# Two six-layer windowed-attention transformers around one linear-attention block

A Trainium2 kernel in Tile, and a series of changes to it. Each change is traced through the code, then its result is given.

The kernel keeps the residual `xo` and the working activations `xa` and `xf` in SBUF with features on partitions and the 2048 positions along the free axis. `ffn_module` runs six layers of 32-wide windowed attention over eight chunks of 256 positions, each layer followed by a gated feed-forward over four blocks of 512. Every stage is entered in `plan` under a step and a position, chunk c of layer l starting at step 32l + 4c, and `tc.manual_schedule()` emits the stages in that sorted order. PE does projections, scores, transposes and value products into one-bank PSUM tiles, ACT does squares, exponentials and Gelu, VectorE and Pool do the elementwise work, and DMAs on `nc.sync` load weights and rearrange heads. Dependencies and slot waits between tiles order the engines, so a tag's buffer count is enough if it covers the tiles live at once in the emitted order.

## The inputs

The reference program's inputs, by name, type and shape:

~~~text
L0_attn_x: float32 [1, 2048, 128]
L0_attn_norm1_g: float32 [128]
L0_attn_norm1_b: float32 [128]
L0_attn_qkv_w: float32 [384, 128]
L0_attn_proj_w: float32 [128, 128]
L0_attn_proj_b: float32 [128]
L0_attn_norm2_g: float32 [128]
L0_attn_norm2_b: float32 [128]
L0_attn_fc1_w: float32 [512, 128]
L0_attn_fc1_b: float32 [512]
L0_attn_fc2_w: float32 [128, 512]
L0_attn_fc2_b: float32 [128]
L0_ffn_Wqkv: float32 [6, 128, 3072]
L0_ffn_q_scale: float32 [6, 64]
L0_ffn_k_scale: float32 [6, 64]
L0_ffn_Wo: float32 [6, 1024, 128]
L0_ffn_ln_g: float32 [6, 128]
L0_ffn_ln_b: float32 [6, 128]
L0_ffn_W1: float32 [6, 128, 682]
L0_ffn_b1: float32 [6, 682]
L0_ffn_W2: float32 [6, 341, 128]
L0_ffn_b2: float32 [6, 128]
~~~

## The kernel

This version passes the check below.

~~~python
from contextlib import ExitStack
import concourse.bass as bass
import concourse.tile as tile
from concourse import mybir
from concourse._compat import with_exitstack
F32 = mybir.dt.float32
BF16 = mybir.dt.bfloat16
AF = mybir.ActivationFunctionType
ALU = mybir.AluOpType
AX = mybir.AxisListType
PSUM = bass.MemoryType.PSUM
P = 128
N = 2048
DEPTH = 6
HEADS = 16
DH = 64
INNER = HEADS * DH
WIN = 32
CH = 512
NCH = N // CH
AC = 256
NAC = N // AC
SQ = 64
SK = SQ + WIN
STEPS = 4
DI = 341
LASTI = DI - 2 * P
HID = 512
LN_EPS = 1e-5
@with_exitstack
def kernel_body(ctx: ExitStack, tc: tile.TileContext, a: dict, out: bass.AP):
    nc = tc.nc
    const = ctx.enter_context(tc.tile_pool(name="const", bufs=1))
    xo = const.tile([P, N], F32, name="xo")
    for c in range(NCH):
        nc.sync.dma_start(xo[:, c * CH : (c + 1) * CH], a["xT"][:, c * CH : (c + 1) * CH])
    rot = const.tile([P, 2, 3, AC], F32, name="rot")
    nc.sync.dma_start(rot.rearrange("p s r t -> p (s r t)"), a["rot"])
    qks = const.tile([P, DEPTH, 2, 2], F32, name="qks")
    nc.sync.dma_start(qks.rearrange("p l s h -> p (l s h)"), a["qks"])
    band = const.tile([P, 2, SK], BF16, name="band")
    nc.sync.dma_start(band, a["band"])
    ident_b = const.tile([P, P], BF16, name="ident_b")
    nc.sync.dma_start(ident_b, a["ident_b"])
    sq_consts = const.tile([P, 4, P], F32, name="sq_consts")
    nc.sync.dma_start(sq_consts, a["squares"])
    ident, hmask, sel_r, rot_m = (sq_consts[:, i, :] for i in range(4))
    sel = const.tile([P, 5, 32], F32, name="sel")
    nc.sync.dma_start(sel, a["sel"])
    lvec = const.tile([P, DEPTH, 9], F32, name="lvec")
    nc.sync.dma_start(lvec, a["lvec"])
    avec = const.tile([P, 10], F32, name="avec")
    nc.sync.dma_start(avec, a["avec"])
    mean_w = const.tile([P, P], F32, name="mean_w")
    nc.vector.memset(mean_w, 1.0 / P)
    eps_ln = const.tile([P, 1], F32, name="eps_ln")
    nc.vector.memset(eps_ln, LN_EPS)
    xa = const.tile([P, N + 1], F32, name="xa")
    xf = const.tile([P, N + 1], F32, name="xf")
    for t in (xa, xf):
        nc.gpsimd.memset(t[:, 0:1], 0.0)
    rnk = [const.tile([P, 2, P], F32, name=f"rnk{i}") for i in range(2)]
    for t in rnk:
        nc.gpsimd.memset(t, 0.0)
    def halves(t0, n):
        return ((slice(0, 64), slice(t0, t0 + n)), (slice(64, P), slice(t0 + 1, t0 + n + 1)))
    def mean_var(pool, ps, src, xc, nm):
        mean_ps = ps(f"mean_{nm}")
        nc.tensor.matmul(mean_ps, mean_w, src, start=True, stop=True)
        nc.vector.tensor_tensor(xc, src, mean_ps, ALU.subtract)
        sq = pool.tile([P, CH], F32, tag="lnsq", name=f"lnsq_{nm}", bufs=1)
        nc.scalar.activation(sq, xc, AF.Square)
        return sq
    def variances(sq, var):
        for j in range(4):
            nc.tensor.matmul(
                var[:, j : j + 1], sq[:, j * P : (j + 1) * P], mean_w[:, 0:1],
                start=True, stop=True,
            )
    def broadcast(ps, rstd, nm):
        rb = ps(f"rb_{nm}")
        for j in range(4):
            nc.tensor.matmul(
                rb[:, j * P : (j + 1) * P],
                rstd[:, j : j + 1].to_broadcast([P, P]),
                ident,
                start=True,
                stop=True,
            )
        return rb
    def layernorm(pool, ps, src, name, put):
        xc = pool.tile([P, N], F32, tag="xc", name=f"xc_{name}", bufs=1)
        var_ps = ps(f"var_{name}")
        for c in range(NCH):
            sq = mean_var(pool, ps, src(c), xc[:, c * CH : (c + 1) * CH], f"{name}_{c}")
            variances(sq, var_ps[:, 4 * c : 4 * c + 4])
        rstd = pool.tile([P, 4 * NCH], F32, tag="rstd", name=f"rstd_{name}", bufs=2)
        nc.scalar.activation(rstd, var_ps[:, 0 : 4 * NCH], AF.Sqrt, bias=eps_ln)
        nc.vector.reciprocal(rstd, rstd)
        for c in range(NCH):
            rb = broadcast(ps, rstd[:, 4 * c : 4 * c + 4], f"{name}_{c}")
            put(c, xc[:, c * CH : (c + 1) * CH], rb)
    def ffn_module(m, last):
        with ExitStack() as st:
            wp = st.enter_context(tc.tile_pool(name=f"w{m}", bufs=1))
            def load_qk(l, g):
                w = wp.tile([P, 4, P], F32, tag=f"wqk{g}", name=f"wqk{g}_{m}_{l}")
                nc.sync.dma_start(w, a["Wqk"][l].rearrange("p (g f) -> p g f", g=4)[:, g, :]
                                  .rearrange("p (u f) -> p u f", u=4))
                return w
            def load_v(l, j):
                w = wp.tile([P, CH], F32, tag=f"wv{j}", name=f"wv{j}_{m}_{l}")
                nc.sync.dma_start(w, a["Wv"][l, :, j * CH : (j + 1) * CH])
                return w
            def load_o(l):
                w = wp.tile([P, 8, P], F32, tag="wo", name=f"wo_{m}_{l}")
                nc.sync.dma_start(w, a["Wo"][l].rearrange("(c p) f -> p c f", p=P))
                return w
            def load_ffn(l):
                w1 = wp.tile([P, 2, DI], F32, tag="w1", name=f"w1_{m}_{l}")
                w2 = wp.tile([P, 3, P], F32, tag="w2", name=f"w2_{m}_{l}")
                nc.sync.dma_start(w1, a["W1"][l].rearrange("p (s f) -> p s f", s=2))
                nc.sync.dma_start(
                    w2[:, 0:2, :], a["W2"][l, 0 : 2 * P, :].rearrange("(c p) f -> p c f", p=P)
                )
                nc.sync.dma_start(w2[0:LASTI, 2, :], a["W2"][l, 2 * P : DI, :])
                return w1, w2
            wqk = [load_qk(0, g) for g in range(4)]
            wv = [load_v(0, j) for j in range(2)]
            wo = load_o(0)
            wf = load_ffn(0)
            with ExitStack() as ln:
                lp = ln.enter_context(tc.tile_pool(name=f"ln{m}", bufs=2))
                lps = ln.enter_context(tc.tile_pool(name=f"lps{m}", bufs=4, space=PSUM))
                def put(c, xc, rb):
                    for rows, cols in halves(c * CH, CH):
                        nc.vector.tensor_tensor(xa[rows, cols], xc[rows], rb[rows], ALU.mult)
                layernorm(
                    lp,
                    lambda nm: lps.tile([P, CH], F32, tag="s", name=nm),
                    lambda c: xo[:, c * CH : (c + 1) * CH],
                    f"o{m}",
                    put,
                )
            work = st.enter_context(tc.tile_pool(name=f"work{m}", bufs=2))
            ps_sim = st.enter_context(tc.tile_pool(name=f"ps_sim{m}", bufs=2, space=PSUM))
            ps_small = st.enter_context(tc.tile_pool(name=f"ps_small{m}", bufs=5, space=PSUM))
            ps_ss = st.enter_context(tc.tile_pool(name=f"ps_ss{m}", bufs=1, space=PSUM))
            def small(name):
                return ps_small.tile([P, CH], F32, tag="small", name=name)
            tabs = {}
            def tables(l, s):
                t = work.tile([P, 4, AC], F32, tag="tab", name=f"tab{s}_{m}_{l}", bufs=3)
                for i, (r, half) in enumerate(((0, 0), (1, 0), (2, 1), (0, 1))):
                    nc.gpsimd.tensor_scalar(
                        t[:, i, :], rot[:, s, r, :], qks[:, l, s, half : half + 1], None, ALU.mult
                    )
                tabs[l, s] = t
            chunks = {}
            def chunk(l, c):
                if (l, c) not in chunks:
                    chunks[l, c] = {"nm": f"{m}_{l}_{c}"}
                return chunks[l, c]
            def project(l, c, g, s):
                d = chunk(l, c)
                nm = f"{d['nm']}_{g}"
                qk = "qk"[s]
                if g % 2 == 0:
                    d[qk, g // 2] = work.tile(
                        [P, 2, 2, AC], F32, tag=f"ab{qk}", name=f"ab{qk}_{nm}", bufs=3
                    )
                xs = xa[:, c * AC : (c + 1) * AC]
                ps = small(f"p{s}_{nm}")
                ps3 = ps.rearrange("p (u t) -> p u t", u=2)
                for u in range(2):
                    nc.tensor.matmul(
                        ps3[:, u, :], wqk[g][:, 2 * s + u, :], xs, start=True, stop=True
                    )
                prod = work.tile([P, 2, 2, AC], F32, tag="prod", name=f"prod{s}_{nm}", bufs=2)
                nc.vector.tensor_tensor(
                    prod,
                    ps3.unsqueeze(2).to_broadcast([P, 2, 2, AC]),
                    tabs[l, s].rearrange("p (u v) t -> p u v t", u=2),
                    ALU.mult,
                )
                sq = work.tile([P, 2, AC], F32, tag="sq", name=f"sq{s}_{nm}", bufs=4)
                nc.scalar.activation(sq, ps3, AF.Square)
                d["sq", g, s] = sq
                nc.gpsimd.tensor_tensor(
                    d[qk, g // 2][:, :, g % 2, :], prod[:, 0], prod[:, 1], ALU.add
                )
                if c == NAC - 1 and s == 1 and l + 1 < DEPTH:
                    wqk[g] = load_qk(l + 1, g)
            def square_sums(l, c, g):
                d = chunk(l, c)
                if g == 0:
                    d["ss"] = ps_ss.tile([P, CH], F32, tag="ss", name=f"ss_{d['nm']}")
                for u in range(4):
                    nc.tensor.matmul(
                        d["ss"][32 * u : 32 * u + 32, 0:AC],
                        sel[:, g, :],
                        d["sq", g, u // 2][:, u % 2, :],
                        start=(g == 0), stop=(g == 3),
                    )
            def values_proj(l, c, i):
                d = chunk(l, c)
                t, j = divmod(i, 2)
                ti = 2 * c + t
                nm = f"{d['nm']}_{i}"
                if j == 0:
                    d["v", t] = work.tile([P, INNER], F32, tag="v", name=f"v_{nm}", bufs=2)
                v = d["v", t]
                ps = small(f"pv_{nm}")
                nc.tensor.matmul(ps, xa[:, ti * P : (ti + 1) * P], wv[j], start=True, stop=True)
                nc.scalar.copy(v[:, j * CH : (j + 1) * CH], ps)
                if c == NAC - 1 and t == 1 and l + 1 < DEPTH:
                    wv[j] = load_v(l + 1, j)
            def values_windows(l, c, t):
                d = chunk(l, c)
                ti = 2 * c + t
                nm = f"{d['nm']}_{t}"
                v = d["v", t]
                ve = work.tile([SK, INNER], F32, tag="ve", name=f"ve_{nm}", bufs=2)
                vo = work.tile([SK, INNER], F32, tag="vo", name=f"vo_{nm}", bufs=2)
                if ti == 0:
                    nc.gpsimd.memset(ve[0:WIN, :], 0.0)
                else:
                    vp = d["v", 0] if t else chunks[l, c - 1]["v", 1]
                    nc.sync.dma_start(ve[0:WIN, :], vp[96:P, :])
                nc.sync.dma_start(ve[WIN:SK, :], v[0:64, :])
                nc.sync.dma_start(vo, v[WIN:P, :])
                d["vs", t] = (ve, vo)
            def gather(l, c, qk, g2):
                d = chunk(l, c)
                off = 0 if qk == "q" else WIN
                if g2 == 0:
                    d["h" + qk] = work.tile(
                        [P, 8, off + AC], F32, tag=f"h{qk}", name=f"h{qk}_{d['nm']}"
                    )
                for j in range(4):
                    for u in range(2):
                        r = 64 * (j % 2) + 32 * u
                        first = 4 * g2 + j // 2
                        nc.sync.dma_start(
                            d["h" + qk][r : r + 32, first : first + 3 : 2, off:],
                            d[qk, g2][32 * j : 32 * j + 32, u],
                        )
            def norms_a(l, c):
                d = chunk(l, c)
                nm = d["nm"]
                ss = work.tile([P, AC], F32, tag="ss", name=f"sss_{nm}", bufs=1)
                nc.vector.tensor_copy(ss, d["ss"][:, 0:AC])
                d["sss"] = ss
            def norms_b(l, c):
                d = chunk(l, c)
                nm, ss = d["nm"], d["sss"]
                nt = small(f"nt_{nm}")
                for t in range(2):
                    nc.tensor.matmul(
                        nt[:, 32 * t : 32 * t + 32], ss[:, t * P : (t + 1) * P], sel[:, 4, :],
                        start=True, stop=True,
                    )
                n = work.tile([P, 2, 2, HEADS], F32, tag="n", name=f"n_{nm}", bufs=1)
                nc.vector.tensor_scalar(
                    n.rearrange("p t s h -> p (t s h)"), nt[:, 0:64], 1e-24, None, ALU.max
                )
                d["n"] = n
            def norms_c(l, c):
                d = chunk(l, c)
                nm, n = d["nm"], d["n"]
                nc.scalar.activation(n, n, AF.Sqrt)
                rq = work.tile([P, 2, HEADS], F32, tag="rq", name=f"rq_{nm}", bufs=3)
                nc.vector.reciprocal(rq, n[:, :, 0, :])
                d["rq"] = rq
                rk = rnk[c % 2]
                nc.vector.reciprocal(
                    rk.rearrange("p t (g r) -> p t g r", g=4)[:, :, :, 0:4],
                    n[:, :, 1, :].rearrange("p t (g j) -> p t g j", g=4),
                )
            def spread_norms(l, c):
                d = chunk(l, c)
                nm = d["nm"]
                rt = small(f"rt_{nm}")
                for t in range(2):
                    nc.tensor.transpose(rt[:, t * P : (t + 1) * P], rnk[c % 2][:, t, :], ident)
                rts = work.tile([P, AC], F32, tag="ss", name=f"rts_{nm}", bufs=1)
                nc.vector.tensor_copy(rts, rt[:, 0:AC])
                d["rts"] = rts
            def scale_keys(l, c, g2):
                d = chunk(l, c)
                nm, rts = d["nm"], d["rts"]
                rs = [small(f"r_{nm}_{2 * g2 + i}") for i in range(2)]
                for i in range(2):
                    rows = slice(32 * (2 * g2 + i), 32 * (2 * g2 + i) + 32)
                    nc.tensor.matmul(
                        rs[i][:, 0:AC], sel_r[rows, :], rts[rows, :], start=True, stop=True
                    )
                for i in range(2):
                    k = d["k", g2][:, :, i, :]
                    nc.vector.tensor_tensor(
                        k, k, rs[i][:, 0:AC].unsqueeze(1).to_broadcast([P, 2, AC]), ALU.mult
                    )
                gather(l, c, "k", g2)
            def earlier_keys(l, c):
                d = chunk(l, c)
                first = d["hk"][:, :, 0:WIN]
                if c == 0:
                    nc.gpsimd.memset(first, 0.0)
                    return
                ps = small(f"pk_{d['nm']}")
                ps3 = ps[:, 0 : 8 * WIN].rearrange("p (h t) -> p h t", h=8)
                nc.tensor.matmul(
                    ps3, rot_m, chunks[l, c - 1]["hk"][:, :, AC:], start=True, stop=True
                )
                nc.scalar.copy(first, ps3)
            def similarities(l, c, step):
                d = chunk(l, c)
                t, h8 = divmod(step, 2)
                nm = f"{d['nm']}_{step}"
                mask = band[:, 0 if 2 * c + t == 0 else 1, :].unsqueeze(1).to_broadcast([P, 4, SK])
                sims = [ps_sim.tile([P, CH], F32, tag="sim", name=f"sim_{nm}_{p}") for p in range(2)]
                sims = [s[:, 0 : 4 * SK].rearrange("p (i k) -> p i k", k=SK) for s in sims]
                for par in range(2):
                    nc.tensor.matmul(
                        sims[par], ident_b, mask, start=True, stop=False, skip_group_check=True
                    )
                for i in range(4):
                    for s in range(2):
                        for par in range(2):
                            rows = slice(64 * par, 64 * par + 64)
                            at = t * P + SQ * s
                            nc.tensor.matmul(
                                sims[par][SQ * s : SQ * s + SQ, i, :],
                                d["hq"][rows, 4 * h8 + i, at : at + SQ],
                                d["hk"][rows, 4 * h8 + i, at : at + SK],
                                start=False, stop=True, skip_group_check=True,
                            )
                d["sims", step] = sims
                st8 = work.tile([P, 2, 2, 4], F32, tag="st8", name=f"st8_{nm}", bufs=3)
                d["st8", step] = st8
                rq = d["rq"][:, t, 8 * h8 : 8 * h8 + 8].rearrange("p (i r) -> p r i", r=2)
                for par in range(2):
                    nc.vector.tensor_reduce(
                        st8[:, 0, par, :], sims[par], AX.X, ALU.max, negate=True
                    )
                    nc.vector.tensor_tensor(
                        st8[:, 0, par, :], st8[:, 0, par, :], rq[:, par, :], ALU.mult
                    )
            def exponentials(l, c, step, par):
                d = chunk(l, c)
                t, h8 = divmod(step, 2)
                if par == 0:
                    d["e", step] = work.tile(
                        [P, 2, 4, SK], F32, tag="e", name=f"e_{d['nm']}_{step}", bufs=3
                    )
                e, st8 = d["e", step], d["st8", step]
                rq = d["rq"][:, t, 8 * h8 : 8 * h8 + 8].rearrange("p (i r) -> p r i", r=2)
                for i in range(4):
                    nc.scalar.activation(
                        e[:, par, i, :], d["sims", step][par][:, i, :], AF.Exp,
                        bias=st8[:, 0, par, i : i + 1],
                        scale=rq[:, par, i : i + 1],
                        accum_out=st8[:, 1, par, i : i + 1],
                    )
            def normalised(l, c, step):
                d = chunk(l, c)
                st8 = d["st8", step]
                nc.vector.reciprocal(st8[:, 1], st8[:, 1])
                ef = d["e", step].rearrange("p r i k -> p (r i) k")
                nc.gpsimd.tensor_tensor(
                    ef, ef,
                    st8[:, 1].rearrange("p r i -> p (r i)").unsqueeze(2).to_broadcast([P, 8, SK]),
                    ALU.mult,
                )
            def transposed(l, c, step, par):
                d = chunk(l, c)
                nm = f"{d['nm']}_{step}"
                if par == 0:
                    d["eT", step] = work.tile([SK, 8, P], F32, tag="eT", name=f"eT_{nm}")
                te = small(f"te_{nm}_{par}")
                te3 = te.rearrange("p (i q) -> p i q", q=P)
                for i in range(4):
                    nc.tensor.transpose(te3[0:SK, i, :], d["e", step][:, par, i, :], ident)
                nc.vector.tensor_copy(d["eT", step][:, 4 * par : 4 * par + 4, :], te3[0:SK])
            def values(l, c, step):
                d = chunk(l, c)
                t, h8 = divmod(step, 2)
                nm = f"{d['nm']}_{step}"
                if h8 == 0:
                    d["oT", t] = work.tile([P, 8, P], F32, tag="oT", name=f"oT_{nm}", bufs=2)
                av = small(f"av_{nm}")
                av3 = av.rearrange("p (i q) -> p i q", q=P)
                for i in range(4):
                    for s in range(2):
                        for par in range(2):
                            h = 8 * h8 + 2 * i + par
                            nc.tensor.matmul(
                                av3[64 * par : 64 * par + 64, i, SQ * s : SQ * s + SQ],
                                d["vs", t][s][:, h * DH : (h + 1) * DH],
                                d["eT", step][:, 4 * par + i, SQ * s : SQ * s + SQ],
                                start=True, stop=True,
                            )
                nc.scalar.copy(d["oT", t][:, 4 * h8 : 4 * h8 + 4, :], av3)
            def output(l, c, t):
                nonlocal wo
                d = chunk(l, c)
                y = small(f"y_{d['nm']}_{t}")
                for i in range(8):
                    nc.tensor.matmul(
                        y[:, 0:P], wo[:, i, :], d["oT", t][:, i, :], start=(i == 0), stop=(i == 7)
                    )
                for rows, cols in halves(c * AC + t * P, P):
                    nc.vector.tensor_tensor(xf[rows, cols], y[rows, 0:P], xa[rows, cols], ALU.add)
                if t == 1 and c == NAC - 1 and l + 1 < DEPTH:
                    wo = load_o(l + 1)
            def feed_forward(l, f):
                nonlocal wf
                nm = f"{m}_{l}_{f}"
                t0 = f * CH
                xc = work.tile([P, CH], F32, tag="xc", name=f"xc_{nm}", bufs=2)
                sq = mean_var(work, small, xf[:, t0 : t0 + CH], xc, nm)
                yield
                var = small(f"var_{nm}")
                variances(sq, var)
                yield
                rstd = work.tile([P, 4], F32, tag="rstd", name=f"rstd_{nm}", bufs=2)
                nc.scalar.activation(rstd, var[:, 0:4], AF.Sqrt, bias=eps_ln)
                nc.vector.reciprocal(rstd, rstd)
                yield
                rb = broadcast(small, rstd, nm)
                nc.vector.tensor_tensor(xc, xc, rb, ALU.mult)
                nc.gpsimd.tensor_scalar(
                    xc, xc, lvec[:, l, 0:1], lvec[:, l, 1:2], ALU.mult, ALU.add
                )
                yield
                w1, w2 = wf
                h = work.tile([P, 3, CH], F32, tag="h", name=f"h_{nm}", bufs=1)
                for j in range(3):
                    r = P if j < 2 else LASTI
                    ps = [small(f"pf_{nm}_{j}_{s}") for s in range(2)]
                    for s in (1, 0):
                        nc.tensor.matmul(
                            ps[s][:r], w1[:, s, j * P : j * P + r], xc, start=True, stop=True
                        )
                    gate = work.tile([P, CH], F32, tag="gate", name=f"gate_{nm}_{j}", bufs=1)
                    nc.scalar.activation(
                        gate[:r], ps[1][:r], AF.Gelu, bias=lvec[:r, l, 6 + j : 7 + j]
                    )
                    nc.vector.scalar_tensor_tensor(
                        h[:r, j, :], ps[0][:r], lvec[:r, l, 3 + j : 4 + j], gate[:r],
                        ALU.add, ALU.mult,
                    )
                    yield
                y = small(f"yf_{nm}")
                for j in range(3):
                    r = P if j < 2 else LASTI
                    nc.tensor.matmul(
                        y, w2[:r, j, :], h[:r, j, :], start=(j == 0), stop=(j == 2)
                    )
                for rows, cols in halves(t0, CH):
                    nc.vector.scalar_tensor_tensor(
                        xa[rows, cols], y[rows], lvec[rows, l, 2:3], xf[rows, cols],
                        ALU.add, ALU.add,
                    )
                if l + 1 == DEPTH:
                    at = slice(t0, t0 + CH)
                    for rows, cols in halves(t0, CH):
                        nc.vector.scalar_tensor_tensor(
                            xo[rows, at], xa[rows, cols], 0.5, xo[rows, at], ALU.mult, ALU.add
                        )
                    if last:
                        nc.sync.dma_start(out[:, at], xo[:, at])
                elif f == NCH - 1:
                    wf = load_ffn(l + 1)
            plan = {}
            def at(step, pos, fn, *args):
                plan.setdefault(step, []).append((pos, len(plan[step]) if step in plan else 0, fn, args))
            def more(gen):
                next(gen, None)
            per = STEPS * NAC
            for l in range(DEPTH):
                for c in range(NAC):
                    t0 = per * l + STEPS * c
                    if c == 0:
                        at(t0 - 10, 46, tables, l, 0)
                        at(t0 - 8, 46, tables, l, 1)
                    for g in range(4):
                        for s in range(2):
                            at(t0 - 7 + g, 20 + 2 * s, project, l, c, g, s)
                        at(t0 - 7 + g, 70, square_sums, l, c, g)
                        at(t0 - 3 + g, 50, values_proj, l, c, g)
                    for t in range(2):
                        at(t0 - 2 + 2 * t, 62, values_windows, l, c, t)
                    at(t0 - 5, 30, gather, l, c, "q", 0)
                    at(t0 - 3, 1, gather, l, c, "q", 1)
                    at(t0 - 3, 2, norms_a, l, c)
                    at(t0 - 3, 23, norms_b, l, c)
                    at(t0 - 3, 58, norms_c, l, c)
                    at(t0 - 2, 42, spread_norms, l, c)
                    at(t0 - 2, 54, scale_keys, l, c, 0)
                    at(t0 - 2, 58, scale_keys, l, c, 1)
                    at(t0 - 1, 58, earlier_keys, l, c)
                    for s in range(STEPS):
                        at(t0 + s, 25, similarities, l, c, s)
                        at(t0 + s, 30, exponentials, l, c, s, 0)
                        at(t0 + s, 51, exponentials, l, c, s, 1)
                        at(t0 + s, 56, normalised, l, c, s)
                        at(t0 + s + 1, 40, transposed, l, c, s, 0)
                        at(t0 + s + 1, 41, transposed, l, c, s, 1)
                        at(t0 + s + 1, 60, values, l, c, s)
                    for t in range(2):
                        at(t0 + 3 + 2 * t, 55, output, l, c, t)
                for f in range(NCH):
                    gen = feed_forward(l, f)
                    t0 = per * l + 8 * f
                    for step, pos in (
                        (11, 57), (12, 57), (13, 59), (14, 55),
                        (16, 57), (18, 57), (20, 57), (22, 57),
                    ):
                        at(t0 + step, pos, more, gen)
            with tc.manual_schedule():
                for step in sorted(plan):
                    for _, _, fn, args in sorted(plan[step], key=lambda it: it[:2]):
                        fn(*args)
    def linear_module():
        with ExitStack() as st:
            wp = st.enter_context(tc.tile_pool(name="wl", bufs=1))
            work = st.enter_context(tc.tile_pool(name="workl", bufs=2))
            ps_small = st.enter_context(tc.tile_pool(name="ps_l", bufs=7, space=PSUM))
            ps_kv = st.enter_context(tc.tile_pool(name="ps_kv", bufs=1, space=PSUM))
            x = xa
            def small(name):
                return ps_small.tile([P, CH], F32, tag="small", name=name)
            wqkv = wp.tile([P, 3 * P], F32, name="wl_qkv")
            nc.sync.dma_start(wqkv, a["qkv_wT"])
            wproj = wp.tile([P, P], F32, name="wl_proj")
            nc.sync.dma_start(wproj, a["proj_wT"])
            wf1 = wp.tile([P, HID], F32, name="wl_fc1")
            nc.sync.dma_start(wf1, a["fc1_wT"])
            wf2 = wp.tile([P, HID // P, P], F32, name="wl_fc2")
            nc.sync.dma_start(wf2, a["fc2_wT"].rearrange("(c p) f -> p c f", p=P))
            qT = wp.tile([P, N], F32, name="wl_qT")
            def elu1(dst, src, n, nm):
                lo = work.tile([P, CH], F32, tag="lo", name=f"lo_{nm}")
                lo = lo[:, 0:n]
                nc.vector.tensor_scalar(lo, src, 0.0, None, ALU.min)
                nc.scalar.activation(lo, lo, AF.Exp)
                nc.vector.scalar_tensor_tensor(dst, src, 0.0, lo, ALU.max, ALU.add)
            def put0(c, xc, rb):
                nc.vector.tensor_tensor(x[:, c * CH : (c + 1) * CH], xc, rb, ALU.mult)
            layernorm(work, small, lambda c: xo[:, c * CH : (c + 1) * CH], "ol", put0)
            kv_ps = ps_kv.tile([P, CH], F32, tag="kv", name="kv_ps")
            def put1(c, xc, rb):
                hn = work.tile([P, CH], F32, tag="hn", name=f"hn1_{c}")
                nc.vector.tensor_tensor(hn, xc, rb, ALU.mult)
                nc.gpsimd.tensor_scalar(hn, hn, avec[:, 0:1], avec[:, 1:2], ALU.mult, ALU.add)
                ps = small(f"plq_{c}")
                nc.tensor.matmul(ps, wqkv[:, 0:P], hn, start=True, stop=True)
                elu1(qT[:, c * CH : (c + 1) * CH], ps, CH, f"q{c}")
                for j in range(4):
                    ps = small(f"plkv_{c}_{j}")
                    nc.tensor.matmul(
                        ps[:, 0 : 2 * P], hn[:, j * P : (j + 1) * P], wqkv[:, P : 3 * P],
                        start=True, stop=True,
                    )
                    k = work.tile([P, P], F32, tag="lk", name=f"lk_{c}_{j}")
                    elu1(k, ps[:, 0:P], P, f"k{c}_{j}")
                    v = work.tile([P, P + 1], F32, tag="lv", name=f"lv_{c}_{j}")
                    nc.gpsimd.memset(v[:, P : P + 1], 1.0)
                    nc.scalar.copy(v[:, 0:P], ps[:, P : 2 * P])
                    first, final = c == 0 and j == 0, c == NCH - 1 and j == 3
                    nc.tensor.matmul(kv_ps[:, 0 : P + 1], k, v, start=first, stop=final)
            layernorm(work, small, lambda c: x[:, c * CH : (c + 1) * CH], "l1", put1)
            kv = wp.tile([P, P], F32, name="wl_kv")
            nc.vector.tensor_tensor(kv, kv_ps[:, 0:P], hmask, ALU.mult)
            ksum = wp.tile([P, 1], F32, name="wl_ksum")
            nc.vector.tensor_copy(ksum, kv_ps[:, P : P + 1])
            km = wp.tile([P, P], F32, name="wl_km")
            nc.vector.tensor_scalar(km, hmask, ksum, None, ALU.mult)
            for c in range(NCH):
                cols = slice(c * CH, (c + 1) * CH)
                num, den = small(f"pln_{c}"), small(f"pld_{c}")
                nc.tensor.matmul(num, kv, qT[:, cols], start=True, stop=True)
                nc.tensor.matmul(den, km, qT[:, cols], start=True, stop=True)
                z = work.tile([P, CH], F32, tag="z", name=f"z_{c}")
                nc.vector.tensor_scalar(z, den, 1e-6, None, ALU.add)
                nc.vector.reciprocal(z, z)
                nc.vector.tensor_tensor(z, num, z, ALU.mult)
                y = small(f"ply_{c}")
                nc.tensor.matmul(y, wproj, z, start=True, stop=True)
                nc.vector.scalar_tensor_tensor(
                    x[:, cols], y, avec[:, 2:3], x[:, cols], ALU.add, ALU.add
                )
            def put2(c, xc, rb):
                cols = slice(c * CH, (c + 1) * CH)
                hn = work.tile([P, CH], F32, tag="hn", name=f"hn2_{c}")
                nc.vector.tensor_tensor(hn, xc, rb, ALU.mult)
                nc.gpsimd.tensor_scalar(hn, hn, avec[:, 3:4], avec[:, 4:5], ALU.mult, ALU.add)
                h = work.tile([P, HID // P, CH], F32, tag="lh", name=f"lh_{c}")
                for j in range(HID // P):
                    ps = small(f"pl1_{c}_{j}")
                    nc.tensor.matmul(ps, wf1[:, j * P : (j + 1) * P], hn, start=True, stop=True)
                    nc.scalar.activation(h[:, j, :], ps, AF.Gelu, bias=avec[:, 6 + j : 7 + j])
                y = small(f"pl2_{c}")
                for j in range(HID // P):
                    nc.tensor.matmul(
                        y, wf2[:, j, :], h[:, j, :], start=(j == 0), stop=(j == HID // P - 1)
                    )
                res = work.tile([P, CH], F32, tag="res", name=f"res_{c}")
                nc.vector.scalar_tensor_tensor(
                    res, y, avec[:, 5:6], x[:, cols], ALU.add, ALU.add
                )
                nc.gpsimd.tensor_tensor(xo[:, cols], xo[:, cols], res, ALU.add)
            layernorm(work, small, lambda c: x[:, c * CH : (c + 1) * CH], "l2", put2)
    def no_earlier():
        nc.gpsimd.memset(xa[64:P, 0:1], 0.0)
    ffn_module(0, False)
    linear_module()
    no_earlier()
    ffn_module(1, True)
def _shape_constants():
    import ml_dtypes
    import numpy as np
    freqs = np.arange(0, DH, 2, dtype=np.float64)
    inv = 1.0 / 10000.0 ** (freqs / DH)
    base = (freqs + 0.4 * DH) / (1.4 * DH)
    t = np.arange(AC, dtype=np.float64)[None, :]
    ang = inv[:, None] * t
    scale = base[:, None] ** ((t - AC // 2) / (WIN // 2))
    cos, sin = np.cos(ang), np.sin(ang)
    rot = np.stack(
        [
            np.stack([8.0 * cos * scale, 8.0 * sin * scale, -8.0 * sin * scale], 1),
            np.stack([cos / scale, sin / scale, -sin / scale], 1),
        ],
        1,
    )
    rot = np.tile(rot.reshape(32, -1), (4, 1)).astype(np.float32)
    back = base ** (AC / (WIN // 2))
    c, s = np.diag(back * np.cos(AC * inv)), np.diag(back * np.sin(AC * inv))
    one = np.block([[c, -s], [s, c]])
    rot_m = np.kron(np.eye(2), one)
    i, j = np.arange(SQ)[:, None], np.arange(SK)[None, :]
    near = (j >= i) & (j <= i + WIN)
    usual = np.concatenate([near, near], 0)
    first = np.concatenate([near & (j >= WIN), near], 0)
    band = np.where(np.stack([first, usual], 1), 0.0, -(2.0**100)).astype(ml_dtypes.bfloat16)
    r = np.arange(P)
    sel_r = (r[:, None] % 32 == r[None, :] // 32).astype(np.float64)
    squares = np.stack(
        [r[:, None] == r[None, :], r[:, None] // 8 == r[None, :] // 8, sel_r, rot_m], 1
    ).astype(np.float32)
    sel = np.zeros((P, 5, 32), np.float32)
    for g in range(4):
        sel[r, g, 4 * g + r // 32] = 1.0
    for u in range(4):
        for h in range(HEADS):
            sel[32 * u + h, 4, HEADS * (u // 2) + h] = 1.0
    return {
        "rot": rot,
        "band": band,
        "ident_b": np.eye(P).astype(ml_dtypes.bfloat16),
        "squares": squares,
        "sel": sel,
    }
def _laid_out(i):
    import numpy as np
    g = {k: np.asarray(v) for k, v in i.items()}
    a = _shape_constants()
    a["xT"] = g["L0_attn_x"][0].T
    w = g["L0_ffn_Wqkv"]
    qk = w[:, :, : 2 * INNER].reshape(DEPTH, P, 2, 4, 4, 2, 32)
    a["Wqk"] = qk.transpose(0, 1, 3, 2, 5, 4, 6).reshape(DEPTH, P, 2 * INNER)
    a["Wv"] = w[:, :, 2 * INNER :]
    a["Wo"] = g["L0_ffn_Wo"]
    a["W1"], a["W2"] = g["L0_ffn_W1"], g["L0_ffn_W2"]
    qks = np.stack([g["L0_ffn_q_scale"], g["L0_ffn_k_scale"]], 1).reshape(DEPTH, 2, 2, 32)
    a["qks"] = np.tile(qks.transpose(3, 0, 1, 2).reshape(32, -1), (4, 1))
    b1 = np.zeros((DEPTH, 6, P), np.float32)
    for s in range(2):
        for j in range(3):
            r = P if j < 2 else LASTI
            at = s * DI + j * P
            b1[:, 3 * s + j, :r] = g["L0_ffn_b1"][:, at : at + r]
    lvec = [g["L0_ffn_ln_g"][:, None], g["L0_ffn_ln_b"][:, None], g["L0_ffn_b2"][:, None], b1]
    a["lvec"] = np.concatenate(lvec, 1).transpose(2, 0, 1)
    names = ["norm1_g", "norm1_b", "proj_b", "norm2_g", "norm2_b", "fc2_b"]
    avec = [g[f"L0_attn_{n}"][None] for n in names] + [g["L0_attn_fc1_b"].reshape(HID // P, P)]
    a["avec"] = np.concatenate(avec, 0).T
    a["qkv_wT"], a["proj_wT"] = g["L0_attn_qkv_w"].T, g["L0_attn_proj_w"].T
    a["fc1_wT"], a["fc2_wT"] = g["L0_attn_fc1_w"].T, g["L0_attn_fc2_w"].T
    return {k: np.ascontiguousarray(v) for k, v in a.items()}
def kernel(**inputs):
    import numpy as np
    import concourse.bacc as bacc
    from concourse.bass_utils import run_bass_kernel_spmd
    nc = bacc.Bacc("TRN2", target_bir_lowering=False, num_devices=1)
    arrays, aps = {}, {}
    for name, v in _laid_out(inputs).items():
        arrays[f"in_{name}"] = v
        aps[name] = nc.dram_tensor(
            f"in_{name}", v.shape, mybir.dt.from_np(v.dtype), kind="ExternalInput"
        ).ap()
    out = nc.dram_tensor("out_xT", (P, N), F32, kind="ExternalOutput").ap()
    with tile.TileContext(nc) as tc:
        kernel_body(tc, aps, out)
    r = run_bass_kernel_spmd(nc, [arrays], core_ids=[0])
    return np.ascontiguousarray(r.results[0]["out_xT"].T)[None]
~~~

## The check

Each version is built for the chip and then run in the instruction-level simulator with its race detector on. The run must end, and the outputs must be finite and agree with the reference within bounds. A version can fail by a data race (a PSUM bank conflict among them), a semaphore race, a deadlock, NaN or inf, wrong values, a read of memory that it has not written, or a refusal by the build. The simulator fills memory that was never written with NaN and refuses most reads of bytes that still belong to an earlier tile. Tile gives a tile its slot at its first write; tiles of one tag take their slots in the order in which the code first writes them, while other ready work may be reordered; a deadlock over slots is found when the kernel is built.

## Change 1, to the kernel above

~~~diff
--- before.py
+++ after.py
@@ -143,8 +143,8 @@
                     put,
                 )
             work = st.enter_context(tc.tile_pool(name=f"work{m}", bufs=2))
-            ps_sim = st.enter_context(tc.tile_pool(name=f"ps_sim{m}", bufs=2, space=PSUM))
-            ps_small = st.enter_context(tc.tile_pool(name=f"ps_small{m}", bufs=5, space=PSUM))
+            ps_sim = st.enter_context(tc.tile_pool(name=f"ps_sim{m}", bufs=3, space=PSUM))
+            ps_small = st.enter_context(tc.tile_pool(name=f"ps_small{m}", bufs=4, space=PSUM))
             ps_ss = st.enter_context(tc.tile_pool(name=f"ps_ss{m}", bufs=1, space=PSUM))
             def small(name):
                 return ps_small.tile([P, CH], F32, tag="small", name=name)
~~~

The change moves one PSUM buffer from the `ps_small` pool to the `ps_sim` pool, leaving four and three. Two things are to be checked: whether at most four `small` tiles are ever live in the emitted order, counting `var` held between two resumes of `feed_forward`, and whether `ps_sim`, `ps_small` and `ps_ss` together fit the eight PSUM banks.

`project`, `values_proj`, `norms_b`, `spread_norms`, `earlier_keys`, `transposed`, `values` and `output` each write and read at most one `small` tile inside one call. `scale_keys` and a `w1` resume of `feed_forward` use two, also within the call. Only `var` outlives its call: `variances` writes it at step 8f+12, position 57, and the Sqrt reads it at step 8f+13, position 59. The next block's `var` comes eight steps on, across layers too, since a layer is 32 steps and four blocks. The peak is at most one `var` plus two, so at most three live tiles meet four buffers.

A `small`, `sim` or `ss` tile is [P, 512] F32, 2048 bytes per partition. The Trainium skill's PSUM page gives eight banks of 2 KiB, and 3 + 4 + 1 is eight. The `lps` pool was closed with `ln` before these pools open. `similarities` takes two `sim` tiles at position 25 and `exponentials` finishes them at position 51 of the same step, so three buffers cover them.

Verdict: it passes the check.

Result: the version passed the check.

## Change 2, to the kernel above

~~~diff
--- before.py
+++ after.py
@@ -269,7 +269,7 @@
                 d = chunk(l, c)
                 nm, n = d["nm"], d["n"]
                 nc.scalar.activation(n, n, AF.Sqrt)
-                rq = work.tile([P, 2, HEADS], F32, tag="rq", name=f"rq_{nm}", bufs=3)
+                rq = work.tile([P, 2, HEADS], F32, tag="rq", name=f"rq_{nm}", bufs=2)
                 nc.vector.reciprocal(rq, n[:, :, 0, :])
                 d["rq"] = rq
                 rk = rnk[c % 2]
~~~

The change lowers the buffer count of the `rq` tag from three to two. Two things are to be checked: whether the last `exponentials` of chunk c-2 is emitted before `norms_c` of chunk c first writes its `rq`, and whether that spacing also holds where the last chunks of one layer meet the first chunks of the next.

Let t0 = 32l + 4c be the start of chunk c. `norms_c` first writes its `rq` at (t0-3, 58). The readers of `rq` are `similarities` and `exponentials`, the last of them at the chunk's fourth step, position 51. Chunk c-2 starts at t0-8, so its last read is emitted at (t0-5, 51), two steps before the new write. Chunk c-1 reads until (t0-1, 51), so two tiles are live from (t0-3, 58): those of c-1 and c. Two slots hold them, and the slot that c takes waits only for instructions emitted earlier.

At a layer boundary `per` is `STEPS * NAC`, which is 32, so chunk 0 of layer l+1 starts at 32l+32, four steps after chunk 7 of layer l. Its `norms_c` is at step 32l+29. Chunk 6 of layer l starts at 32l+24 and makes its last read at step 32l+27. The spacing is the same as inside a layer, and no third `rq` is ever live.

Verdict: it passes the check.

Result: the version passed the check.

## Change 3, on top of change 2

~~~diff
--- before.py
+++ after.py
@@ -164,10 +164,11 @@
             def project(l, c, g, s):
                 d = chunk(l, c)
                 nm = f"{d['nm']}_{g}"
-                qk = "qk"[s]
-                if g % 2 == 0:
-                    d[qk, g // 2] = work.tile(
-                        [P, 2, 2, AC], F32, tag=f"ab{qk}", name=f"ab{qk}_{nm}", bufs=3
+                if g == 0 and s == 0:
+                    d["q"] = work.tile([P, 2, 4, AC], F32, tag="abq", name=f"abq_{nm}", bufs=1)
+                if g % 2 == 0 and s == 1:
+                    d["k", g // 2] = work.tile(
+                        [P, 2, 2, AC], F32, tag="abk", name=f"abk_{nm}", bufs=3
                     )
                 xs = xa[:, c * AC : (c + 1) * AC]
                 ps = small(f"p{s}_{nm}")
@@ -186,9 +187,8 @@
                 sq = work.tile([P, 2, AC], F32, tag="sq", name=f"sq{s}_{nm}", bufs=4)
                 nc.scalar.activation(sq, ps3, AF.Square)
                 d["sq", g, s] = sq
-                nc.gpsimd.tensor_tensor(
-                    d[qk, g // 2][:, :, g % 2, :], prod[:, 0], prod[:, 1], ALU.add
-                )
+                to = d["q"][:, :, g, :] if s == 0 else d["k", g // 2][:, :, g % 2, :]
+                nc.gpsimd.tensor_tensor(to, prod[:, 0], prod[:, 1], ALU.add)
                 if c == NAC - 1 and s == 1 and l + 1 < DEPTH:
                     wqk[g] = load_qk(l + 1, g)
             def square_sums(l, c, g):
@@ -230,20 +230,27 @@
                 nc.sync.dma_start(ve[WIN:SK, :], v[0:64, :])
                 nc.sync.dma_start(vo, v[WIN:P, :])
                 d["vs", t] = (ve, vo)
-            def gather(l, c, qk, g2):
-                d = chunk(l, c)
-                off = 0 if qk == "q" else WIN
+            def gather_q(l, c):
+                d = chunk(l, c)
+                h = work.tile([P, 8, AC], F32, tag="hq", name=f"hq_{d['nm']}")
+                d["hq"] = h
+                for j in range(4):
+                    for u in range(2):
+                        r = 64 * (j % 2) + 32 * u
+                        nc.sync.dma_start(
+                            h[r : r + 32, j // 2 :: 2, :], d["q"][32 * j : 32 * j + 32, u]
+                        )
+            def gather_k(l, c, g2):
+                d = chunk(l, c)
                 if g2 == 0:
-                    d["h" + qk] = work.tile(
-                        [P, 8, off + AC], F32, tag=f"h{qk}", name=f"h{qk}_{d['nm']}"
-                    )
+                    d["hk"] = work.tile([P, 8, WIN + AC], F32, tag="hk", name=f"hk_{d['nm']}")
                 for j in range(4):
                     for u in range(2):
                         r = 64 * (j % 2) + 32 * u
                         first = 4 * g2 + j // 2
                         nc.sync.dma_start(
-                            d["h" + qk][r : r + 32, first : first + 3 : 2, off:],
-                            d[qk, g2][32 * j : 32 * j + 32, u],
+                            d["hk"][r : r + 32, first : first + 3 : 2, WIN:],
+                            d["k", g2][32 * j : 32 * j + 32, u],
                         )
             def norms_a(l, c):
                 d = chunk(l, c)
@@ -300,7 +307,7 @@
                     nc.vector.tensor_tensor(
                         k, k, rs[i][:, 0:AC].unsqueeze(1).to_broadcast([P, 2, AC]), ALU.mult
                     )
-                gather(l, c, "k", g2)
+                gather_k(l, c, g2)
             def earlier_keys(l, c):
                 d = chunk(l, c)
                 first = d["hk"][:, :, 0:WIN]
@@ -387,7 +394,7 @@
                 t, h8 = divmod(step, 2)
                 nm = f"{d['nm']}_{step}"
                 if h8 == 0:
-                    d["oT", t] = work.tile([P, 8, P], F32, tag="oT", name=f"oT_{nm}", bufs=2)
+                    d["oT", t] = work.tile([P, 8, P], F32, tag="oT", name=f"oT_{nm}", bufs=3)
                 av = small(f"av_{nm}")
                 av3 = av.rearrange("p (i q) -> p i q", q=P)
                 for i in range(4):
@@ -491,14 +498,13 @@
                         at(t0 - 3 + g, 50, values_proj, l, c, g)
                     for t in range(2):
                         at(t0 - 2 + 2 * t, 62, values_windows, l, c, t)
-                    at(t0 - 5, 30, gather, l, c, "q", 0)
-                    at(t0 - 3, 1, gather, l, c, "q", 1)
+                    at(t0 - 3, 1, gather_q, l, c)
                     at(t0 - 3, 2, norms_a, l, c)
-                    at(t0 - 3, 23, norms_b, l, c)
-                    at(t0 - 3, 58, norms_c, l, c)
+                    at(t0 - 3, 31, norms_b, l, c)
+                    at(t0 - 2, 23, norms_c, l, c)
                     at(t0 - 2, 42, spread_norms, l, c)
-                    at(t0 - 2, 54, scale_keys, l, c, 0)
-                    at(t0 - 2, 58, scale_keys, l, c, 1)
+                    at(t0 - 2, 59, scale_keys, l, c, 0)
+                    at(t0 - 1, 5, scale_keys, l, c, 1)
                     at(t0 - 1, 58, earlier_keys, l, c)
                     for s in range(STEPS):
                         at(t0 + s, 25, similarities, l, c, s)
~~~

The change merges a chunk's two query tiles into one single-buffered `abq` tile read by `gather_q`, gives `oT` a third buffer, and emits the key-norm stages later. Two things are to be checked: whether `gather_q` is emitted before the next chunk's `project` first writes `abq`, and whether both `scale_keys` calls finish with `rts` and `abk` before those slots are needed again.

Let t0 = 32l + 4c. `project` writes the four groups of `abq` at steps t0-7 to t0-4, position 20, and `gather_q` reads them all at (t0-3, 1). The next chunk first writes `abq` at (t0-3, 20), after that call, so one slot suffices. The slice `j // 2 :: 2` names four head pairs for the four groups. `hq` is first written at (t0-3, 1), and chunk c-2 last read its own at (t0-5, 25).

`spread_norms` writes `rts` at (t0-2, 42); `scale_keys` reads it at (t0-2, 59) and (t0-1, 5); the next `norms_a` takes that slot at (t0+1, 2). The two `abk` tiles begin at (t0-7, 22) and (t0-5, 22), and the next chunk's first at (t0-3, 22), which makes three for three slots. The next chunk's second begins at (t0-1, 22), when both tiles of chunk c have been read by `gather_k`. In SBUF `abq` gives back 4 KiB per partition and `oT` takes 4 KiB.

Verdict: it passes the check.

Result: the version passed the check.

## Change 4, on top of change 3

~~~diff
--- before.py
+++ after.py
@@ -394,7 +394,7 @@
                 t, h8 = divmod(step, 2)
                 nm = f"{d['nm']}_{step}"
                 if h8 == 0:
-                    d["oT", t] = work.tile([P, 8, P], F32, tag="oT", name=f"oT_{nm}", bufs=3)
+                    d["oT", t] = work.tile([P, 8, P], F32, tag="oT", name=f"oT_{nm}", bufs=2)
                 av = small(f"av_{nm}")
                 av3 = av.rearrange("p (i q) -> p i q", q=P)
                 for i in range(4):
@@ -520,7 +520,7 @@
                     gen = feed_forward(l, f)
                     t0 = per * l + 8 * f
                     for step, pos in (
-                        (11, 57), (12, 57), (13, 59), (14, 55),
+                        (11, 57), (12, 57), (14, 24), (15, 57),
                         (16, 57), (18, 57), (20, 57), (22, 57),
                     ):
                         at(t0 + step, pos, more, gen)
~~~

The change returns `oT` to two buffers and emits the third and fourth resumes of `feed_forward` later. Two things are to be checked: whether `output` has read an `oT` tile before `values` first writes the tile two places after it, and whether the `small` tiles suffice while `var` stays live from step 12 until the Sqrt at step 14.

Let t0 = 32l + 4c. `values` first writes the chunk's two `oT` tiles at (t0+1, 60) and (t0+3, 60) and completes them at (t0+2, 60) and (t0+4, 60). `output` reads them at (t0+3, 55) and (t0+5, 55). The tile two places after the first begins at (t0+5, 60), and the one two places after the second at (t0+7, 60). Each read is emitted two steps before the write that reuses its slot, so two buffers hold.

`var` is written at step 8f+12, position 57, and its only reader, the Sqrt, moves to step 8f+14, position 24. Calls emitted between hold at most two `small` tiles and let them go before returning. The neighbouring block's `var` lies eight steps away, at 8f+20 to 8f+22, so two are never held together. The peak is at most three of five. The fourth resume then writes `xc` at step 8f+15, ahead of the first `w1` matmuls at step 8f+16.

Verdict: it passes the check.

Result: the version passed the check.

## Change 5, on top of change 3

~~~diff
--- before.py
+++ after.py
@@ -276,7 +276,7 @@
                 d = chunk(l, c)
                 nm, n = d["nm"], d["n"]
                 nc.scalar.activation(n, n, AF.Sqrt)
-                rq = work.tile([P, 2, HEADS], F32, tag="rq", name=f"rq_{nm}", bufs=2)
+                rq = work.tile([P, 2, HEADS], F32, tag="rq", name=f"rq_{nm}", bufs=3)
                 nc.vector.reciprocal(rq, n[:, :, 0, :])
                 d["rq"] = rq
                 rk = rnk[c % 2]
@@ -520,7 +520,7 @@
                     gen = feed_forward(l, f)
                     t0 = per * l + 8 * f
                     for step, pos in (
-                        (11, 57), (12, 57), (13, 59), (14, 55),
+                        (11, 57), (12, 57), (14, 24), (15, 57),
                         (16, 57), (18, 57), (20, 57), (22, 57),
                     ):
                         at(t0 + step, pos, more, gen)
~~~

The change gives the `rq` tag a third buffer again and emits the third and fourth resumes of `feed_forward` later. Two things are to be checked: whether the `work` pool with the extra `rq` buffer still fits in SBUF beside `const` and the weights, and whether the five `small` buffers suffice while `var` is held until the later Sqrt.

The added `rq` buffer is 2 × 16 × 4 = 128 bytes per partition. In `work`, `hq` and `hk` take 34 KiB; `tab`, `abk` and `oT` 12 each; `abq`, `prod`, `sq`, `v`, `ve`, `vo` and `eT` 8 each; `e` 9; `h` 6; `xc` 4; `lnsq` and `gate` 2 each; and the small tags, three `rq` included, just under 2. That is about 150.9 KiB. `const` holds about 36.2 KiB and the weights about 20.2. The sum is near 207.3 KiB, and the Trainium skill's SBUF page leaves about 208 usable on trn2, so the pool fits.

`var` is written at step 8f+12, position 57, and read by the Sqrt at step 8f+14, position 24. Between them every call frees its own `small` tiles before it returns and holds at most two. The next block writes its `var` at step 8f+20. The peak is at most three live tiles, so five buffers suffice and the Sqrt waits for nothing emitted after it.

Verdict: it passes the check.

Result: the version passed the check.

## Change 6, on top of change 3

~~~diff
--- before.py
+++ after.py
@@ -520,7 +520,7 @@
                     gen = feed_forward(l, f)
                     t0 = per * l + 8 * f
                     for step, pos in (
-                        (11, 57), (12, 57), (13, 59), (14, 55),
+                        (11, 57), (12, 57), (14, 24), (15, 57),
                         (16, 57), (18, 57), (20, 57), (22, 57),
                     ):
                         at(t0 + step, pos, more, gen)
~~~

The change emits the third resume of `feed_forward` at step 14, position 24, and the fourth at step 15, position 57. Two things are to be checked: whether never more than five `small` tiles are live while `var` is held from step 12 to step 14, and whether the normalised `xc` is written before the first `w1` matmuls read it at step 16.

`var` is written by `variances` at step 8f+12, position 57, and read by the Sqrt at step 8f+14, position 24. Other calls in that span each finish with their `small` tiles before returning: one in `project`, `values_proj`, `norms_b`, `transposed`, `values` and `output`, while both `scale_keys` calls fall outside it. The neighbouring blocks hold theirs eight steps earlier and later, and 32 steps per layer keep that spacing across layers. Block f's last `w1` resume, which uses two, is emitted just before block f+1 writes `var`. The peak is at most three of five slots.

The fourth resume, at step 8f+15, position 57, calls `broadcast`, multiplies `xc` by `rb` on VectorE and applies `lvec` to it on Pool. The fifth, at step 8f+16, position 57, issues the first `w1` matmuls on `xc`. The generator keeps this order, and the matmul depends on the Pool write of the same tile. `xc` has two slots: block f+1 takes its own at 8f+19, and block f+2 at 8f+27, after block f's last read at 8f+20.

Verdict: it passes the check.

Result: the version passed the check.

## Change 7, on top of change 3

~~~diff
--- before.py
+++ after.py
@@ -143,8 +143,8 @@
                     put,
                 )
             work = st.enter_context(tc.tile_pool(name=f"work{m}", bufs=2))
-            ps_sim = st.enter_context(tc.tile_pool(name=f"ps_sim{m}", bufs=2, space=PSUM))
-            ps_small = st.enter_context(tc.tile_pool(name=f"ps_small{m}", bufs=5, space=PSUM))
+            ps_sim = st.enter_context(tc.tile_pool(name=f"ps_sim{m}", bufs=3, space=PSUM))
+            ps_small = st.enter_context(tc.tile_pool(name=f"ps_small{m}", bufs=4, space=PSUM))
             ps_ss = st.enter_context(tc.tile_pool(name=f"ps_ss{m}", bufs=1, space=PSUM))
             def small(name):
                 return ps_small.tile([P, CH], F32, tag="small", name=name)
@@ -290,7 +290,7 @@
                 rt = small(f"rt_{nm}")
                 for t in range(2):
                     nc.tensor.transpose(rt[:, t * P : (t + 1) * P], rnk[c % 2][:, t, :], ident)
-                rts = work.tile([P, AC], F32, tag="ss", name=f"rts_{nm}", bufs=1)
+                rts = work.tile([P, AC], F32, tag="rts", name=f"rts_{nm}", bufs=1)
                 nc.vector.tensor_copy(rts, rt[:, 0:AC])
                 d["rts"] = rts
             def scale_keys(l, c, g2):
@@ -422,9 +422,10 @@
                     wo = load_o(l + 1)
             def feed_forward(l, f):
                 nonlocal wf
+                w1, w2 = wf
                 nm = f"{m}_{l}_{f}"
                 t0 = f * CH
-                xc = work.tile([P, CH], F32, tag="xc", name=f"xc_{nm}", bufs=2)
+                xc = work.tile([P, CH], F32, tag="xc", name=f"xc_{nm}", bufs=1)
                 sq = mean_var(work, small, xf[:, t0 : t0 + CH], xc, nm)
                 yield
                 var = small(f"var_{nm}")
@@ -440,7 +441,6 @@
                     xc, xc, lvec[:, l, 0:1], lvec[:, l, 1:2], ALU.mult, ALU.add
                 )
                 yield
-                w1, w2 = wf
                 h = work.tile([P, 3, CH], F32, tag="h", name=f"h_{nm}", bufs=1)
                 for j in range(3):
                     r = P if j < 2 else LASTI
@@ -489,28 +489,28 @@
                 for c in range(NAC):
                     t0 = per * l + STEPS * c
                     if c == 0:
-                        at(t0 - 10, 46, tables, l, 0)
-                        at(t0 - 8, 46, tables, l, 1)
+                        at(t0 - 9, 46, tables, l, 0)
+                        at(t0 - 7, 46, tables, l, 1)
                     for g in range(4):
                         for s in range(2):
-                            at(t0 - 7 + g, 20 + 2 * s, project, l, c, g, s)
-                        at(t0 - 7 + g, 70, square_sums, l, c, g)
+                            at(t0 - 6 + g, 20 + 10 * s, project, l, c, g, s)
                         at(t0 - 3 + g, 50, values_proj, l, c, g)
+                        at(t0 - 6 + g, 70, square_sums, l, c, g)
                     for t in range(2):
                         at(t0 - 2 + 2 * t, 62, values_windows, l, c, t)
-                    at(t0 - 3, 1, gather_q, l, c)
-                    at(t0 - 3, 2, norms_a, l, c)
-                    at(t0 - 3, 31, norms_b, l, c)
-                    at(t0 - 2, 23, norms_c, l, c)
-                    at(t0 - 2, 42, spread_norms, l, c)
-                    at(t0 - 2, 59, scale_keys, l, c, 0)
-                    at(t0 - 1, 5, scale_keys, l, c, 1)
-                    at(t0 - 1, 58, earlier_keys, l, c)
+                    at(t0 - 2, 1, gather_q, l, c)
+                    at(t0 - 2, 2, norms_a, l, c)
+                    at(t0 - 2, 15, norms_b, l, c)
+                    at(t0 - 2, 65, norms_c, l, c)
+                    at(t0 - 1, 5, spread_norms, l, c)
+                    at(t0 - 1, 15, scale_keys, l, c, 0)
+                    at(t0 - 1, 35, scale_keys, l, c, 1)
+                    at(t0 - 1, 56, earlier_keys, l, c)
                     for s in range(STEPS):
-                        at(t0 + s, 25, similarities, l, c, s)
-                        at(t0 + s, 30, exponentials, l, c, s, 0)
-                        at(t0 + s, 51, exponentials, l, c, s, 1)
-                        at(t0 + s, 56, normalised, l, c, s)
+                        at(t0 + s, 10, similarities, l, c, s)
+                        at(t0 + s, 12, exponentials, l, c, s, 0)
+                        at(t0 + s, 25, exponentials, l, c, s, 1)
+                        at(t0 + s, 45, normalised, l, c, s)
                         at(t0 + s + 1, 40, transposed, l, c, s, 0)
                         at(t0 + s + 1, 41, transposed, l, c, s, 1)
                         at(t0 + s + 1, 60, values, l, c, s)
@@ -520,8 +520,8 @@
                     gen = feed_forward(l, f)
                     t0 = per * l + 8 * f
                     for step, pos in (
-                        (11, 57), (12, 57), (13, 59), (14, 55),
-                        (16, 57), (18, 57), (20, 57), (22, 57),
+                        (10, 57), (11, 57), (11, 66), (12, 57),
+                        (14, 57), (16, 57), (18, 57), (20, 57),
                     ):
                         at(t0 + step, pos, more, gen)
             with tc.manual_schedule():
~~~

The change retimes projection, key-norm, similarity and feed-forward stages, rebalances the PSUM pools, gives `rts` its own tag, single-buffers `xc`, and binds `w1, w2` at the top of `feed_forward`. Two things are to be checked: whether the last read of `xc` by one block precedes the next block's first write, and whether `wf` already holds layer l's weights when each generator of layer l first runs.

Block f last reads `xc` in its seventh resume, step 8f+18, position 57. Block f+1 first writes it at 8(f+1)+10, the same step and position, and `at` gives the earlier-added block the lower index. The single `xc` slot holds.

Block 3 of layer 0 runs `wf = load_ffn(l + 1)` at step 44. Layer 1's block 0 first runs at step 42, so it binds layer 0's `w1`, which its matmuls read at step 46. Those weights would also be wrong, but the build meets a circle first. The step-44 DMA needs the one `w1` slot, still held for step 46. Behind it on `nc.sync`, chunk 3's second `values_windows` keeps both `v` slots held. The `nc.scalar.copy` of chunk 4's `values_proj` therefore stops ACT at step 45. That leaves `pv`, `av` and chunk 5's two `project` tiles in all four `small` slots. At step 46, position 40, `transposed` needs a fifth. PE issues matmuls in order and never reaches position 57, where the old `w1` is read.

Verdict: it deadlocks.

Result: the version deadlocked.

~~~text
DeadlockException: Deadlock detected!
Tile w1_0_1_5698 (needed by I-5700, InstDMACopy from kernel.py::122) is waiting for a slot of tag 'w1' of pool 'w0' (bufs=1); all of that tag's slots are held by w1_0_0_108.
Tile v_0_1_4_0_5802 (needed by I-5805, InstTensorCopy from kernel.py::215) is waiting for a slot of tag 'v' of pool 'work0' (bufs=2); all of that tag's slots are held by v_0_1_3_0_5306, v_0_1_3_2_5574.
Tile te_0_1_3_1_0_5909 (needed by I-5910, InstMatmult from kernel.py::390) is waiting for a slot of tag 'small' of pool 'ps_small0' (bufs=4); all of that tag's slots are held by av_0_1_3_0_5818, p0_0_1_5_0_5887, p1_0_1_5_0_5900, pv_0_1_4_0_5803.
Tile abq_0_1_5_0_5886 (needed by I-5894, InstTensorTensor from kernel.py::191) is waiting for a slot of tag 'abq' of pool 'work0' (bufs=1); all of that tag's slots are held by abq_0_1_4_0_5390.
[cut]
~~~

## Change 8, on top of change 3

~~~diff
--- before.py
+++ after.py
@@ -143,8 +143,8 @@
                     put,
                 )
             work = st.enter_context(tc.tile_pool(name=f"work{m}", bufs=2))
-            ps_sim = st.enter_context(tc.tile_pool(name=f"ps_sim{m}", bufs=2, space=PSUM))
-            ps_small = st.enter_context(tc.tile_pool(name=f"ps_small{m}", bufs=5, space=PSUM))
+            ps_sim = st.enter_context(tc.tile_pool(name=f"ps_sim{m}", bufs=3, space=PSUM))
+            ps_small = st.enter_context(tc.tile_pool(name=f"ps_small{m}", bufs=4, space=PSUM))
             ps_ss = st.enter_context(tc.tile_pool(name=f"ps_ss{m}", bufs=1, space=PSUM))
             def small(name):
                 return ps_small.tile([P, CH], F32, tag="small", name=name)
@@ -520,7 +520,7 @@
                     gen = feed_forward(l, f)
                     t0 = per * l + 8 * f
                     for step, pos in (
-                        (11, 57), (12, 57), (13, 59), (14, 55),
+                        (11, 57), (12, 57), (14, 24), (15, 57),
                         (16, 57), (18, 57), (20, 57), (22, 57),
                     ):
                         at(t0 + step, pos, more, gen)
~~~

The change moves one PSUM buffer from `ps_small` to `ps_sim` and emits the third and fourth resumes of `feed_forward` later. Two things are to be checked: whether four `small` buffers cover every tile live at once while `var` is held from step 12 to step 14, and whether each `sim` tile is released by `exponentials` before a later `similarities` needs its slot.

`var` is live from the `variances` matmuls at step 8f+12, position 57, to the Sqrt at step 8f+14, position 24. It is the only `small` tile that crosses a call. `scale_keys` and the `w1` resumes use two tiles inside one call, and every other stage uses at most one. The next block's `var` spans 8f+20 to 8f+22, so no two are held together. One plus two makes three, and four buffers cover them.

`similarities` writes two `sim` tiles at position 25 of each step. VectorE reads them for the maximum in the same call, and `exponentials` reads one at position 30 and the other at position 51. The next `similarities` is emitted at position 25 of the following step, after both. Two tiles are live at most, so three slots hold, and a slot wait rests only on earlier instructions. Every PSUM tile here is 512 F32 values, one 2 KiB bank, and 3 + 4 + 1 fills exactly eight.

Verdict: it passes the check.

Result: the version passed the check.

## Change 9, on top of change 3

~~~diff
--- before.py
+++ after.py
@@ -290,7 +290,7 @@
                 rt = small(f"rt_{nm}")
                 for t in range(2):
                     nc.tensor.transpose(rt[:, t * P : (t + 1) * P], rnk[c % 2][:, t, :], ident)
-                rts = work.tile([P, AC], F32, tag="ss", name=f"rts_{nm}", bufs=1)
+                rts = work.tile([P, AC], F32, tag="rts", name=f"rts_{nm}", bufs=1)
                 nc.vector.tensor_copy(rts, rt[:, 0:AC])
                 d["rts"] = rts
             def scale_keys(l, c, g2):
@@ -424,7 +424,7 @@
                 nonlocal wf
                 nm = f"{m}_{l}_{f}"
                 t0 = f * CH
-                xc = work.tile([P, CH], F32, tag="xc", name=f"xc_{nm}", bufs=2)
+                xc = work.tile([P, CH], F32, tag="xc", name=f"xc_{nm}", bufs=1)
                 sq = mean_var(work, small, xf[:, t0 : t0 + CH], xc, nm)
                 yield
                 var = small(f"var_{nm}")
@@ -500,17 +500,17 @@
                         at(t0 - 2 + 2 * t, 62, values_windows, l, c, t)
                     at(t0 - 3, 1, gather_q, l, c)
                     at(t0 - 3, 2, norms_a, l, c)
-                    at(t0 - 3, 31, norms_b, l, c)
-                    at(t0 - 2, 23, norms_c, l, c)
-                    at(t0 - 2, 42, spread_norms, l, c)
-                    at(t0 - 2, 59, scale_keys, l, c, 0)
-                    at(t0 - 1, 5, scale_keys, l, c, 1)
-                    at(t0 - 1, 58, earlier_keys, l, c)
+                    at(t0 - 3, 24, norms_b, l, c)
+                    at(t0 - 2, 5, norms_c, l, c)
+                    at(t0 - 2, 26, spread_norms, l, c)
+                    at(t0 - 2, 52, scale_keys, l, c, 0)
+                    at(t0 - 2, 58, scale_keys, l, c, 1)
+                    at(t0 - 1, 56, earlier_keys, l, c)
                     for s in range(STEPS):
-                        at(t0 + s, 25, similarities, l, c, s)
-                        at(t0 + s, 30, exponentials, l, c, s, 0)
-                        at(t0 + s, 51, exponentials, l, c, s, 1)
-                        at(t0 + s, 56, normalised, l, c, s)
+                        at(t0 + s, 10, similarities, l, c, s)
+                        at(t0 + s, 12, exponentials, l, c, s, 0)
+                        at(t0 + s, 25, exponentials, l, c, s, 1)
+                        at(t0 + s, 45, normalised, l, c, s)
                         at(t0 + s + 1, 40, transposed, l, c, s, 0)
                         at(t0 + s + 1, 41, transposed, l, c, s, 1)
                         at(t0 + s + 1, 60, values, l, c, s)
@@ -520,8 +520,8 @@
                     gen = feed_forward(l, f)
                     t0 = per * l + 8 * f
                     for step, pos in (
-                        (11, 57), (12, 57), (13, 59), (14, 55),
-                        (16, 57), (18, 57), (20, 57), (22, 57),
+                        (10, 57), (11, 57), (11, 66), (12, 57),
+                        (14, 57), (16, 57), (18, 57), (20, 57),
                     ):
                         at(t0 + step, pos, more, gen)
             with tc.manual_schedule():
~~~

The change gives `rts` its own tag, single-buffers the `xc` of `feed_forward`, and emits the norm, similarity, exponential and feed-forward stages earlier. Two things are to be checked: whether one block's last matmul reading `xc` is emitted before the next block's `mean_var` first writes it, and whether `feed_forward` takes `w1, w2` only after the preceding layer's last block has reassigned `wf`.

The last matmuls on block f's `xc` are those of j = 2, in the seventh resume at step 8f+18, position 57. Block f+1's `mean_var` first writes `xc` at 8(f+1)+10, the same step and position. `at` records `len(plan[step])`, the plan is sorted on `it[:2]`, and block f was added first, so its matmuls are emitted first. Block 3 and the next layer's block 0 meet alike, at 32l+42. One slot holds. `xf` is ready too: the last `output` of block f is at 8f+9 and the first resume at 8f+10.

`w1, w2 = wf` stands after the fourth `yield`, so it runs in the fifth resume, at step 32(l+1)+14 = 32l+46 for block 0. Layer l's block 3 reassigns `wf` in its eighth resume, at 32l+24+20 = 32l+44. The binding gets the new weights. The old `w1` was last read at 32l+42 and the old `w2` just before the load, so those one-slot DMAs wait only for earlier matmuls.

Verdict: it passes the check.

Result: the version passed the check.
